# Feed-forward output projection issued in four pieces, with a per-half handoff to the residual add

A Trainium2 kernel in raw Bass, reviewed for correctness before it was run.

## The reference

~~~python
import numpy as np
import jax
import jax.numpy as jnp
def _softmax(x, axis=-1):
    return jax.nn.softmax(x, axis=axis)
def _gelu(x):
    return jax.nn.gelu(x, approximate=True)
def _silu(x):
    return jax.nn.silu(x)
def _sigmoid(x):
    return jax.nn.sigmoid(x)
def _layernorm(x, axis=-1, eps=1e-05):
    m = jnp.mean(x, axis=axis, keepdims=True)
    v = jnp.var(x, axis=axis, keepdims=True)
    return (x - m) / jnp.sqrt(v + eps)
def _scatter_add(tgt, idx, src, axis=0):
    return tgt.at[idx].add(src)
def _segment_sum(src, seg, n):
    return jax.ops.segment_sum(src, seg, n)
kernel_name = 'mk_xattn_seq_d2_seqx_r4_6e86c1'
def setup_inputs(seed: int=0):
    np.random.seed(seed)
    _w = jnp.asarray
    def _rec_inputs():
        import jax
        import jax.numpy as jnp
        _rk = jax.random.key(seed)
        x = -0.0002928 + 1 * jax.random.normal(jax.random.fold_in(_rk, 1), (8, 256, 256), jnp.float32)
        _lenS = 256 - jax.random.randint(jax.random.fold_in(_rk, 7), (8,), 0, max(1, 256 // 4) + 1, jnp.int32)
        _lenS2 = 256 - jax.random.randint(jax.random.fold_in(_rk, 8), (8,), 0, max(1, 256 // 4) + 1, jnp.int32)
        _ctx_1024P = jax.random.normal(jax.random.fold_in(_rk, 11), (8, 16, 256), jnp.float32)
        _ctx_1024c = jax.random.dirichlet(jax.random.fold_in(_rk, 511), 0.3 * jnp.ones((16,), jnp.float32), (8, 256))
        _ctx_1024t = jnp.einsum('bsk,bkd->bsd', _ctx_1024c, _ctx_1024P)
        _ctx_1024t = _ctx_1024t * jax.lax.rsqrt(jnp.mean(jnp.square(_ctx_1024t)) + 1e-12) * 0.953939
        ctx_1024 = -1.39393e-06 + 0.999914 * (_ctx_1024t + 0.3 * jax.random.normal(jax.random.fold_in(_rk, 611), (8, 256, 256), jnp.float32))
        _validS = jnp.arange(256)[None, :] < _lenS[:, None]
        _validS2 = jnp.arange(256)[None, :] < _lenS2[:, None]
        _causal = jnp.tril(jnp.ones((256, 256), dtype=bool))
        mask_Bx1xSxS2_bk0 = jnp.logical_not(jnp.broadcast_to(_validS2[:, None, None, :], (8, 1, 256, 256)))
        mask_Bx1xSxS2_bf1 = jnp.ones((8, 1, 256, 256), dtype=bool)
        mask_BxSxS2_ik1 = jnp.where(jnp.broadcast_to(_validS2[:, None, :], (8, 256, 256)), 1, 0).astype(jnp.int32)
        return (x, ctx_1024, mask_Bx1xSxS2_bk0, mask_Bx1xSxS2_bf1, mask_BxSxS2_ik1)
    x, ctx_1024, mask_Bx1xSxS2_bk0, mask_Bx1xSxS2_bf1, mask_BxSxS2_ik1 = _rec_inputs()
    def _L0_xattn_setup():
        import jax, jax.numpy as jnp
        import numpy as np
        import math
        B, L, D, H, DFF = (2, 512, 256, 16, 1024)
        def _mha(xq, xkv, Wq, bq, Wk, bk, Wv, bv, Wo, bo, mask, h):
            b, lq, d = xq.shape
            dk = d // h
            q = (xq @ Wq + bq).reshape(b, lq, h, dk).transpose(0, 2, 1, 3)
            k = (xkv @ Wk + bk).reshape(b, -1, h, dk).transpose(0, 2, 1, 3)
            v = (xkv @ Wv + bv).reshape(b, -1, h, dk).transpose(0, 2, 1, 3)
            scores = jnp.einsum('bhqd,bhkd->bhqk', q, k) / jnp.sqrt(jnp.float32(dk))
            scores = jnp.where(mask, scores, jnp.float32(-1000000000.0))
            prob = jax.nn.softmax(scores, axis=-1)
            out = jnp.einsum('bhqk,bhkd->bhqd', prob, v)
            out = out.transpose(0, 2, 1, 3).reshape(b, lq, d)
            return out @ Wo + bo
        key = jax.random.key(seed)
        ks = jax.random.split(key, 16)
        s = 0.02
        inp = {'tgt': jax.random.normal(ks[0], (B, L, D), jnp.float32), 'encoder_out': jax.random.normal(ks[1], (B, L, D), jnp.float32), 'tgt_mask': jnp.broadcast_to(jnp.tril(jnp.ones((L, L), bool)), (B, 1, L, L)), 'src_tgt_mask': jnp.ones((B, 1, L, L), bool)}
        names = ['sWq', 'sWk', 'sWv', 'sWo', 'cWq', 'cWk', 'cWv', 'cWo']
        for i, n in enumerate(names):
            inp[n] = s * jax.random.normal(ks[2 + i], (D, D), jnp.float32)
            inp['sb' + n[2] if n[0] == 's' else 'cb' + n[2]] = jnp.zeros((D,), jnp.float32)
        inp['W1'] = s * jax.random.normal(ks[10], (D, DFF), jnp.float32)
        inp['b1'] = jnp.zeros((DFF,), jnp.float32)
        inp['W2'] = s * jax.random.normal(ks[11], (DFF, D), jnp.float32)
        inp['b2'] = jnp.zeros((D,), jnp.float32)
        return inp
    _L0_xattn_all = _L0_xattn_setup()
    _L0_xattn_in = {k: v for k, v in _L0_xattn_all.items() if k in ('sWq', 'sbq', 'sWk', 'sbk', 'sWv', 'sbv', 'sWo', 'sbo', 'cWq', 'cbq', 'cWk', 'cbk', 'cWv', 'cbv', 'cWo', 'cbo', 'W1', 'b1', 'W2', 'b2')}
    del _L0_xattn_all
    def _L1_xattn_setup():
        import jax, jax.numpy as jnp
        import numpy as np
        D_MODEL = 256
        N_HEAD = 16
        D_K = D_MODEL // N_HEAD
        LN_EPS = 1e-05
        def _split_heads(x, W):
            B, S, _ = x.shape
            y = jnp.einsum('bsd,ed->bse', x, W)
            return y.reshape(B, S, N_HEAD, D_K).transpose(0, 2, 1, 3)
        key = jax.random.key(seed)
        ks = jax.random.split(key, 9)
        B, S = (4, 512)
        scale = 1.0 / np.sqrt(D_MODEL)
        return {'query': jax.random.normal(ks[0], (B, S, D_MODEL), jnp.float32), 'key': jax.random.normal(ks[1], (B, S, D_MODEL), jnp.float32), 'value': jax.random.normal(ks[2], (B, S, D_MODEL), jnp.float32), 'mask': jax.random.randint(ks[3], (B, S, S), 0, 2, jnp.int32), 'W_Q': jax.random.normal(ks[4], (D_MODEL, D_MODEL), jnp.float32) * scale, 'W_K': jax.random.normal(ks[5], (D_MODEL, D_MODEL), jnp.float32) * scale, 'W_V': jax.random.normal(ks[6], (D_MODEL, D_MODEL), jnp.float32) * scale, 'W_O': jax.random.normal(ks[7], (D_MODEL, D_MODEL), jnp.float32) * scale, 'gamma': jnp.ones((D_MODEL,), jnp.float32), 'beta': jnp.zeros((D_MODEL,), jnp.float32)}
    _L1_xattn_all = _L1_xattn_setup()
    _L1_xattn_in = {k: v for k, v in _L1_xattn_all.items() if k in ('W_Q', 'W_K', 'W_V', 'W_O', 'gamma', 'beta')}
    del _L1_xattn_all
    return {'x': x, 'ctx_1024': ctx_1024, 'mask_Bx1xSxS2_bk0': mask_Bx1xSxS2_bk0, 'mask_Bx1xSxS2_bf1': mask_Bx1xSxS2_bf1, 'mask_BxSxS2_ik1': mask_BxSxS2_ik1, 'L0_xattn_sWq': _L0_xattn_in['sWq'], 'L0_xattn_sbq': _L0_xattn_in['sbq'], 'L0_xattn_sWk': _L0_xattn_in['sWk'], 'L0_xattn_sbk': _L0_xattn_in['sbk'], 'L0_xattn_sWv': _L0_xattn_in['sWv'], 'L0_xattn_sbv': _L0_xattn_in['sbv'], 'L0_xattn_sWo': _L0_xattn_in['sWo'], 'L0_xattn_sbo': _L0_xattn_in['sbo'], 'L0_xattn_cWq': _L0_xattn_in['cWq'], 'L0_xattn_cbq': _L0_xattn_in['cbq'], 'L0_xattn_cWk': _L0_xattn_in['cWk'], 'L0_xattn_cbk': _L0_xattn_in['cbk'], 'L0_xattn_cWv': _L0_xattn_in['cWv'], 'L0_xattn_cbv': _L0_xattn_in['cbv'], 'L0_xattn_cWo': _L0_xattn_in['cWo'], 'L0_xattn_cbo': _L0_xattn_in['cbo'], 'L0_xattn_W1': _L0_xattn_in['W1'], 'L0_xattn_b1': _L0_xattn_in['b1'], 'L0_xattn_W2': _L0_xattn_in['W2'], 'L0_xattn_b2': _L0_xattn_in['b2'], 'L1_xattn_W_Q': _L1_xattn_in['W_Q'], 'L1_xattn_W_K': _L1_xattn_in['W_K'], 'L1_xattn_W_V': _L1_xattn_in['W_V'], 'L1_xattn_W_O': _L1_xattn_in['W_O'], 'L1_xattn_gamma': _L1_xattn_in['gamma'], 'L1_xattn_beta': _L1_xattn_in['beta']}
def reference(x, ctx_1024, mask_Bx1xSxS2_bk0, mask_Bx1xSxS2_bf1, mask_BxSxS2_ik1, L0_xattn_sWq, L0_xattn_sbq, L0_xattn_sWk, L0_xattn_sbk, L0_xattn_sWv, L0_xattn_sbv, L0_xattn_sWo, L0_xattn_sbo, L0_xattn_cWq, L0_xattn_cbq, L0_xattn_cWk, L0_xattn_cbk, L0_xattn_cWv, L0_xattn_cbv, L0_xattn_cWo, L0_xattn_cbo, L0_xattn_W1, L0_xattn_b1, L0_xattn_W2, L0_xattn_b2, L1_xattn_W_Q, L1_xattn_W_K, L1_xattn_W_V, L1_xattn_W_O, L1_xattn_gamma, L1_xattn_beta):
    import jax
    import jax.numpy as jnp
    def _L0_xattn_ref(tgt, encoder_out, tgt_mask, src_tgt_mask, sWq, sbq, sWk, sbk, sWv, sbv, sWo, sbo, cWq, cbq, cWk, cbk, cWv, cbv, cWo, cbo, W1, b1, W2, b2):
        import jax, jax.numpy as jnp
        import numpy as np
        import math
        B, L, D, H, DFF = (2, 512, 256, 16, 1024)
        def _mha(xq, xkv, Wq, bq, Wk, bk, Wv, bv, Wo, bo, mask, h):
            b, lq, d = xq.shape
            dk = d // h
            q = (xq @ Wq + bq).reshape(b, lq, h, dk).transpose(0, 2, 1, 3)
            k = (xkv @ Wk + bk).reshape(b, -1, h, dk).transpose(0, 2, 1, 3)
            v = (xkv @ Wv + bv).reshape(b, -1, h, dk).transpose(0, 2, 1, 3)
            scores = jnp.einsum('bhqd,bhkd->bhqk', q, k) / jnp.sqrt(jnp.float32(dk))
            scores = jnp.where(mask, scores, jnp.float32(-1000000000.0))
            prob = jax.nn.softmax(scores, axis=-1)
            out = jnp.einsum('bhqk,bhkd->bhqd', prob, v)
            out = out.transpose(0, 2, 1, 3).reshape(b, lq, d)
            return out @ Wo + bo
        x = tgt + _mha(tgt, tgt, sWq, sbq, sWk, sbk, sWv, sbv, sWo, sbo, tgt_mask, H)
        x = x + _mha(x, encoder_out, cWq, cbq, cWk, cbk, cWv, cbv, cWo, cbo, src_tgt_mask, H)
        x = x + (jax.nn.relu(x @ W1 + b1) @ W2 + b2)
        return x
    def _L1_xattn_ref(query, key, value, mask, W_Q, W_K, W_V, W_O, gamma, beta):
        import jax, jax.numpy as jnp
        import numpy as np
        D_MODEL = 256
        N_HEAD = 16
        D_K = D_MODEL // N_HEAD
        LN_EPS = 1e-05
        def _split_heads(x, W):
            B, S, _ = x.shape
            y = jnp.einsum('bsd,ed->bse', x, W)
            return y.reshape(B, S, N_HEAD, D_K).transpose(0, 2, 1, 3)
        residual = query
        B, S, _ = query.shape
        q = _split_heads(query, W_Q)
        k = _split_heads(key, W_K)
        v = _split_heads(value, W_V)
        scores = jnp.einsum('bhqd,bhkd->bhqk', q, k) / np.sqrt(D_K)
        scores = jnp.where(mask[:, None, :, :] == 1, jnp.float32(-1000000000.0), scores)
        p = jax.nn.softmax(scores, axis=-1)
        ctx = jnp.einsum('bhqk,bhkd->bhqd', p, v)
        concat = ctx.transpose(0, 2, 1, 3).reshape(B, S, D_MODEL)
        out = jnp.einsum('bsd,ed->bse', concat, W_O) + residual
        mu = jnp.mean(out, axis=-1, keepdims=True)
        var = jnp.mean((out - mu) ** 2, axis=-1, keepdims=True)
        return (out - mu) * jax.lax.rsqrt(var + LN_EPS) * gamma + beta
    x = _L0_xattn_ref(x, ctx_1024, mask_Bx1xSxS2_bk0, mask_Bx1xSxS2_bf1, L0_xattn_sWq, L0_xattn_sbq, L0_xattn_sWk, L0_xattn_sbk, L0_xattn_sWv, L0_xattn_sbv, L0_xattn_sWo, L0_xattn_sbo, L0_xattn_cWq, L0_xattn_cbq, L0_xattn_cWk, L0_xattn_cbk, L0_xattn_cWv, L0_xattn_cbv, L0_xattn_cWo, L0_xattn_cbo, L0_xattn_W1, L0_xattn_b1, L0_xattn_W2, L0_xattn_b2)
    x = _L1_xattn_ref(x, ctx_1024, ctx_1024, mask_BxSxS2_ik1, L1_xattn_W_Q, L1_xattn_W_K, L1_xattn_W_V, L1_xattn_W_O, L1_xattn_gamma, L1_xattn_beta)
    return x
_drawn_inputs = setup_inputs
def setup_inputs(seed=0):
    import zlib
    import numpy as np
    out = dict(_drawn_inputs(seed))
    spreads = {'L0_xattn_sbq': (0.0, 0.8),
     'L0_xattn_sbk': (0.0, 0.8),
     'L0_xattn_sbv': (0.0, 0.284),
     'L0_xattn_sbo': (0.0, 0.1),
     'L0_xattn_cbq': (0.0, 0.8),
     'L0_xattn_cbk': (0.0, 0.8),
     'L0_xattn_cbv': (0.0, 0.291),
     'L0_xattn_cbo': (0.0, 0.1),
     'L0_xattn_b1': (0.0, 0.1),
     'L0_xattn_b2': (0.0, 0.1),
     'L1_xattn_gamma': (1.0, 0.2),
     'L1_xattn_beta': (0.0, 0.1)}
    factors = {'L0_xattn_sWq': 8.0,
     'L0_xattn_sWk': 8.0,
     'L0_xattn_sWv': 2.746,
     'L0_xattn_cWq': 8.0,
     'L0_xattn_cWk': 8.0}
    for name, (base, spread) in spreads.items():
        noise = np.random.default_rng([zlib.crc32(name.encode()), seed]).standard_normal(out[name].shape)
        drawn = base * np.exp(spread * noise) if base else spread * noise
        out[name] = jnp.asarray(drawn.astype(out[name].dtype))
    for name, factor in factors.items():
        out[name] = (out[name] * factor).astype(out[name].dtype)
    return out
~~~

## The kernel before

This version passed the check below.

Parts that the change does not touch are left out, as marked.

~~~python
from contextlib import ExitStack
import numpy as np
import concourse.bass as bass
from concourse import mybir
P = 128
BATCH, TOKENS, WIDTH, HEADS, HIDDEN = 8, 256, 256, 16, 1024
HEAD = WIDTH // HEADS
STAGES = 3
UNITS = STAGES * BATCH
HALVES = WIDTH // P
PAIRS = HEADS // 2
PARTS = 3
HALF_ROWS = PARTS * HEAD
STACK_ROWS = 2 * HALF_ROWS
MAX_ROWS = STACK_ROWS + 4
GROUPS = 4
SHIFT = 6
WEIGH_AFTER = 5
AT = {
    "pe_turn_sums": 0, "dve_normalise": 0, "pe_turn_ctx": 3, "act_take_ctx": 4, "pe_project_out": 6,
    "dve_residual": 7, "dve_norm": 7, "pool_rstd": 8, "dve_norm_out": 9,
    "pe_hidden": (9, 10, 12, 13), "act_relu": (9, 10, 12, 13), "pe_ffn_out": 15, "dve_ffn_residual": 15,
    "pe_turn_max": 1, "act_max_hi": 1, "dve_max_lo": 1, "act_hand_over": 3,
    "dve_allow": 1, "pe_count": 2, "dve_masks": 3, "pe_q": 4, "dve_take_q": 5, "act_part_q": 6, "pool_lo_q": 7,
    "pe_k": 6, "act_take_k": 7, "act_part_k": 8, "pool_lo_k": 10, "pe_v": 8, "dve_take_v": 9,
}
SCALE = HEAD ** -0.5
BIG = 1.0e30
HUGE = 3.0e38
EPS = 1e-5
NEWTON = 3
NEWTON_OPS = 4 * NEWTON
F32 = mybir.dt.float32
F32R = mybir.dt.float32r
BF16 = mybir.dt.bfloat16
U8 = mybir.dt.uint8
I32 = mybir.dt.int32
ALU = mybir.AluOpType
ACT = mybir.ActivationFunctionType
class Unit:
    def __init__(self, n, n_min, p):
        self.n, self.p = n, p
        self.u = n * 2 + p
        self.u_min = 2 * n_min + p
        self.stage = self.u_min // BATCH
        self.valid = 0 <= self.u_min < UNITS
        self.batch = self.u - BATCH * self.stage
def reached(eng, sem, unit, per, count, back=0):
    least = per * (unit.u_min - back) + count
    if unit.u_min - back >= 0 and least > 0:
        eng.wait_ge(sem, unit.u * per + (count - per * back))
def landed(eng, sem, unit, per, back=0):
    if unit.u_min - 2 * back >= 0:
        eng.wait_ge(sem[unit.p], (unit.n - back + 1) * per)
def apart(eng, sem):
    eng.sem_inc(sem, 1)
def steps():
    def work(i):
        out = []
        for par in range(2):
            for ahead in (2, 1, 0, -1, -2):
                u = 2 * i + par + ahead
                has_stage = ahead in (2, -2) and 0 <= u < UNITS
                out.append((u // BATCH if has_stage else 0 <= u < UNITS, u >= 2))
        return out
    runs = []
    for i in range(-1, UNITS // 2 + 1):
        if runs and work(i) == work(runs[-1][0]):
            runs[-1][1] = i + 1
        else:
            runs.append([i, i + 1])
    return runs
def run_steps(eng, body):
    for first, end in steps():
# ... lines 75 to 80 left out
        if end - first == 1:
            two_steps(first)
        else:
            with eng.Fori(first, end) as i:
                two_steps(i)
def head_of(slot):
    return slot // 2 + (slot % 2) * PAIRS
def build(nc, t):
    ctx = ExitStack()
    with ctx:
        def sb(name, shape, dt=F32):
            return ctx.enter_context(nc.sbuf_tensor(name, shape, dt))
        def sem(name):
            return ctx.enter_context(nc.semaphore(name))
# ... lines 95 to 98 left out
        w = [{c: sb(f"w{c}{s}", [P, HALVES, WIDTH]) for c in "qkvo"} for s in range(STAGES)]
        w1 = sb("w1", [P, HALVES, HIDDEN])
        w2 = sb("w2", [P, HIDDEN // P, WIDTH])
        cols = sb("cols", [P, 2 * 3 * HALVES])
        zero_col = sb("zero_col", [P, HALVES])
        b1 = sb("b1", [P, HIDDEN // P])
        b2 = sb("b2", [P, HALVES])
        bv = sb("bv", [P, STAGES, WIDTH])
        gamma = sb("gamma", [P, WIDTH])
# ... lines 108 to 139 left out
        ctx_feat = sb("ctx_feat", [P, HALVES, TOKENS])
        res = two("res", [P, HALVES, TOKENS])
        hid = sb("hid", [P, HIDDEN // P, TOKENS])
        stats = sb("stats", [P, HALVES, 6])
        aggr = sb("aggr", [P, HALVES, 2])
# ... lines 145 to 148 left out
        def bank(name):
            return ctx.enter_context(nc.psum_tensor(name, [P, 512], F32))
# ... lines 151 to 153 left out
        ps_o = bank("ps_o")
        ps_d = [bank(f"ps_d{i}") for i in range(2)]
        x_wait = nc.dram_tensor("x_wait", [UNITS, WIDTH, TOKENS], F32).ap()
        q_img = nc.dram_tensor("q_img", [2, 2, PARTS, HEAD, PAIRS, TOKENS], F32).ap()
        k_img = nc.dram_tensor("k_img", [2, 2, PARTS, HEAD, PAIRS, TOKENS], F32).ap()
        m_img = nc.dram_tensor("m_img", [2, 2, 2, PAIRS, TOKENS], F32).ap()
# ... lines 160 to 167 left out
        sums_turned, ctx_turned, o_mm = sem("sums_turned"), sem("ctx_turned"), sem("o_mm")
        hid_mm, ffn_mm = sem("hid_mm"), sem("ffn_mm")
        allow_set, some_set, none_set, big_set = sem("allow_set"), sem("some_set"), sem("none_set"), sem("big_set")
        bias_a_set, bias_set, q_out, v_out = sem("bias_a_set"), sem("bias_set"), sem("q_out"), sem("v_out")
        max_set, m_lo, rcp_set, normed = sem("max_set"), sem("m_lo"), sem("rcp_set"), sem("normed")
        y_set, y_set2, z_set, handed_v = sem("y_set"), sem("y_set2"), sem("z_set"), sem("handed_v")
        d_done, ln_stats, ln_aggr, ln_gamma, ln_out = (
            sem("d_done"), sem("ln_stats"), sem("ln_aggr"), sem("ln_gamma"), sem("ln_out"))
# ... lines 176 to 180 left out
        CONSTS = 4 * STAGES + 2 + 1 + 2 + 2 + 2 + 1 + 1
        def col(stage, which):
            if stage == 2:
                return zero_col
# ... lines 185 to 190 left out
        def _(sp):
# ... lines 192 to 194 left out
            sp.dma_start(w1[:], feat(t["w1"])).then_inc(const_in, 16)
            sp.dma_start(w2[:], feat(t["w2"])).then_inc(const_in, 16)
            sp.dma_start(cols[:], t["cols"]).then_inc(const_in, 16)
            sp.dma_start(b1[:], t["b1"]).then_inc(const_in, 16)
            sp.dma_start(b2[:], t["b2"]).then_inc(const_in, 16)
            for s in range(2):
                sp.dma_start(bv[:, s, :], t[f"bv{s}"].broadcast_to([P, WIDTH])).then_inc(const_in, 16)
# ... lines 202 to 205 left out
            def load(a):
# ... lines 207 to 209 left out
                apart(sp, sp_passed)
                x_in = t["x"][a.batch] if a.stage == 0 else x_wait[a.u]
                if a.stage > 0:
                    landed(sp, stored, a, 16, back=BATCH // 2)
# ... lines 214 to 221 left out
            def write_stacks(a):
# ... lines 223 to 226 left out
                for parts, img, order, done in ((q_parts, q_img, (0, 0, 1), q_lo), (k_parts, k_img, (0, 1, 0), k_lo)):
                    reached(sp, done, a, 1, 1)
                    apart(sp, sp_passed)
                    for c, part in enumerate(order):
                        dst = img[a.p, :, c].rearrange("t r j q -> j r t q")
                        for t_ in range(HALVES):
                            sp.dma_start(dst[:, :, t_, :], parts[:, part, t_, :].bitcast(F32)).then_inc(img_written[a.p], 16)
            def read_stacks(a, g):
                landed(sp, img_written, a, 16 * 12)
# ... lines 236 to 260 left out
            def load_res(d):
                landed(sp, stored, d, 16, back=1)
                apart(sp, sp_passed)
                x_in = t["x"][d.batch] if d.stage == 0 else x_wait[d.u]
                sp.dma_start(res[d.p][:], feat(x_in)).then_inc(res_ready[d.p], 16)
            def store(d):
                if d.stage == 2:
                    eng_out = t["out"][d.batch].rearrange("(t p) e -> p t e", p=P)
                    sp.wait_ge(ln_out, d.batch + 1)
                    apart(sp, sp_passed)
                    sp.dma_start(eng_out, res[d.p][:]).then_inc(stored[d.p], 16)
                else:
                    reached(sp, d_done, d, 1, 1)
                    apart(sp, sp_passed)
                    sp.dma_start(feat(x_wait[d.u + BATCH]), res[d.p][:]
                                 ).then_inc(stored[d.p], 16)
            def step(a, b, c, c_before, d):
# ... lines 278 to 295 left out
        def _(pe):
            mm = nc.tensor.matmul
            def count_keys(a):
                reached(pe, allow_set, a, 2, 1)
                reached(pe, v_out, a, 1, 1, back=1)
                reached(pe, m_lo, a, 1, 1, back=2)
                for k in range(HALVES):
                    mm(ps_a[:, 0:TOKENS], ones[:], allow[:, 0, k, :], start=(k == 0), stop=(k == HALVES - 1))
                for q in range(HALVES):
                    for k in range(HALVES):
                        last = mm(ps_a[:, TOKENS + 2 * q:TOKENS + 2 * q + 2], allow[:, 0, k, q * P:(q + 1) * P],
                                  ones[:, 0:2], start=(k == 0), stop=(k == HALVES - 1))
                last.then_inc(count_mm, 1)
            def project(weights, moving, done):
                for m in range(HALVES):
                    for k in range(HALVES):
                        last = mm(ps_a[:, m * TOKENS:(m + 1) * TOKENS], weights[:, k, m * P:(m + 1) * P],
                                  moving[:, k, :], start=(k == 0), stop=(k == HALVES - 1))
                last.then_inc(done, 1)
            def project_q(a):
                landed(pe, in_ready, a, 64)
                reached(pe, some_set, a, 1, 1)
                reached(pe, big_set, a, 1, 1)
                project(w[a.stage]["q"], xq[a.p], q_mm)
            def project_k(a):
                reached(pe, q_out, a, 2, 2)
                project(w[a.stage]["k"], xkv[a.p], k_mm)
            def project_v(a):
                reached(pe, k_out, a, 2, 2)
                for m in range(HALVES):
                    for k in range(HALVES):
                        last = mm(ps_a[:, m * WIDTH:(m + 1) * WIDTH], xkv[a.p][:, k, m * P:(m + 1) * P],
                                  w[a.stage]["v"][:, k, :], start=(k == 0), stop=(k == HALVES - 1))
                last.then_inc(v_mm, 1)
            def scores(b, slot):
                if slot % 8 == 0:
# ... lines 332 to 335 left out
                for q in range(HALVES):
                    last = mm(ps_s[slot % 2][:, q * TOKENS:(q + 1) * TOKENS],
                              q_stack[b.p][0:STACK_ROWS, slot // 2, q * P:(q + 1) * P],
                              k_stack[b.p][0:STACK_ROWS, head_of(slot), :], start=True, stop=True)
                last.then_inc(s_mm, 1)
            def turn_max(c):
                reached(pe, max_set, c, 2 * HEADS, 2 * HEADS)
# ... lines 343 to 345 left out
                for q in range(HALVES):
                    last = nc.tensor.transpose(ps_a[0:HEADS, q * P:(q + 1) * P], mx[c.p][:, q, :], ident[:])
                last.then_inc(m_turned, 1)
            def scores_less_max(c, slot):
                if slot == 0:
# ... lines 351 to 353 left out
                if slot < 1:
                    reached(pe, exp_done, c, HEADS, HEADS + slot - 1, back=1)
                mm(ps_t[slot % 2][:], ident16[:], bias_c[c.p][:], start=True, stop=False, skip_group_check=True)
                for k in range(HALVES):
                    last = mm(ps_t[slot % 2][:, k * TOKENS:(k + 1) * TOKENS],
                              k_stack[c.p][0:MAX_ROWS, head_of(slot), k * P:(k + 1) * P],
                              q_stack[c.p][0:MAX_ROWS, slot // 2, :], start=False, stop=(k == HALVES - 1),
                              skip_group_check=True)
                last.then_inc(t_mm, 1)
            def weigh_values(c, g):
                reached(pe, exp_done, c, HEADS, 4 * g + 4)
# ... lines 365 to 368 left out
                for k in range(HALVES):
                    for j in range(4):
                        last = mm(ps_o[32 * j:32 * j + 32, (g % 2) * TOKENS:(g % 2 + 1) * TOKENS],
                                  v_c[c.p][:, k, 4 * g + j, :], probs[:, g % 2, j, k * TOKENS:(k + 1) * TOKENS],
                                  start=(k == 0), stop=(k == HALVES - 1), tile_position=(0, 32 * j))
                last.then_inc(pv_mm, 1)
            def turn_sums(d):
                reached(pe, sums_out, d, 2, 2)
                reached(pe, d_done, d, 1, 1, back=1)
                for q in range(HALVES):
                    for g in range(GROUPS):
                        last = nc.tensor.transpose(ps_d[q][:, g * P:(g + 1) * P],
                                                   sums[d.p][:, g, q * P:(q + 1) * P], ident[:])
                last.then_inc(sums_turned, 1)
            def turn_ctx(d):
                reached(pe, normed, d, 2, 2)
                for f in range(HALVES):
                    for q in range(HALVES):
                        last = nc.tensor.transpose(ps_d[0][:, f * TOKENS + q * P:f * TOKENS + (q + 1) * P],
                                                   ctx_tok[:, q, f * P:(f + 1) * P], ident[:])
                last.then_inc(ctx_turned, 1)
            def project_out(d):
                reached(pe, ctx_out, d, 1, 1)
                wo = w[d.stage]["o"]
                if d.stage < 2:
                    for m in range(HALVES):
                        for k in range(HALVES):
                            last = mm(ps_d[1][:, m * TOKENS:(m + 1) * TOKENS], wo[:, k, m * P:(m + 1) * P],
                                      ctx_feat[:, k, :], start=(k == 0), stop=(k == HALVES - 1))
                else:
                    landed(pe, res_ready, d, 16)
                    for m in range(HALVES):
                        for k in range(HALVES):
                            mm(ps_d[1][:, m * WIDTH:(m + 1) * WIDTH], ctx_feat[:, k, m * P:(m + 1) * P],
                               wo[:, k, :], start=(k == 0), stop=False, skip_group_check=True)
                        for k in range(HALVES):
                            last = mm(ps_d[1][:, m * WIDTH + k * P:m * WIDTH + (k + 1) * P],
                                      res[d.p][:, k, m * P:(m + 1) * P], ident[:], start=False,
                                      stop=(k == HALVES - 1), skip_group_check=True)
                last.then_inc(o_mm, 1)
            def hidden(d, m2):
                if m2 == 0:
                    pe.wait_ge(y_set, (d.batch + 1) * 2)
                elif m2 > 1:
                    pe.wait_ge(relu_done, d.batch * 8 + 2 * (m2 - 1))
                for m in range(2):
                    for k in range(HALVES):
                        o = (2 * m2 + m) * P
                        last = mm(ps_d[m2 % 2][:, m * TOKENS:(m + 1) * TOKENS], w1[:, k, o:o + P],
                                  res[d.p][:, k, :], start=(k == 0), stop=(k == HALVES - 1))
                last.then_inc(hid_mm, 1)
            def ffn_out(d):
                pe.wait_ge(relu_done, (d.batch + 1) * 8)
                for m in range(HALVES):
                    for k in range(HIDDEN // P):
                        last = mm(ps_d[0][:, m * TOKENS:(m + 1) * TOKENS], w2[:, k, m * P:(m + 1) * P],
                                  hid[:, k, :], start=(k == 0), stop=(k == HIDDEN // P - 1))
                last.then_inc(ffn_mm, 1)
            def step(a, b, c, c_before, d):
                for k in range(HEADS):
                    if d.valid and k == AT["pe_turn_sums"]:
                        turn_sums(d)
                    if c.valid and k == AT["pe_turn_max"]:
                        turn_max(c)
                    if a.valid and k == AT["pe_count"]:
                        count_keys(a)
                    if a.valid and k == AT["pe_q"]:
                        project_q(a)
                    if a.valid and k == AT["pe_k"]:
                        project_k(a)
                    if a.valid and k == AT["pe_v"]:
                        project_v(a)
                    if b.valid:
                        scores(b, k)
                    if k < SHIFT and c_before.valid:
                        scores_less_max(c_before, k + HEADS - SHIFT)
                    if k >= SHIFT and c.valid:
                        scores_less_max(c, k - SHIFT)
                    for g in range(GROUPS):
                        at = SHIFT + 4 * g + WEIGH_AFTER
                        of = c if at < HEADS else c_before
                        if of.valid and k == at % HEADS:
                            weigh_values(of, g)
                    if d.valid and k == AT["pe_turn_ctx"]:
                        turn_ctx(d)
                    if d.valid and k == AT["pe_project_out"]:
                        project_out(d)
                    if d.valid and d.stage == 1:
                        for m2 in range(4):
                            if k == AT["pe_hidden"][m2]:
                                hidden(d, m2)
                        if k == AT["pe_ffn_out"]:
                            ffn_out(d)
            pe.wait_ge(const_in, 16 * CONSTS)
            pe.wait_ge(const_set, 5)
            pe.wait_ge(const_set2, 5)
            run_steps(pe, step)
        @block.vector
        def _(dve):
            nc.vector.memset(zero_col[:], 0.0).then_inc(const_set, 1)
            nc.vector.memset(ones[:], 1.0).then_inc(const_set, 1)
            nc.vector.memset(bv[:, 2, :], 0.0).then_inc(const_set, 1)
            for p in range(2):
                nc.vector.memset(v_c[p][:, :, :, HEAD:32], 1.0).then_inc(const_set, 1)
            for p in range(2):
                nc.vector.memset(k_stack[p][0:STACK_ROWS].bitcast(F32), 0.0).then_inc(const_set2, 1)
            dve.wait_ge(const_in, 16 * CONSTS)
            for p in range(2):
                nc.vector.tensor_copy(k_stack[p][STACK_ROWS:P],
                                      max_sign[STACK_ROWS:P, :, None].broadcast_to([P - STACK_ROWS, HEADS, TOKENS])
                                      ).then_inc(const_set2, 1)
            nc.vector.tensor_copy(ident16[:], ident[:]).then_inc(const_set2, 1)
            dve.wait_ge(const_set, 5)
            def set_allow(a):
                landed(dve, in_ready, a, 64)
                reached(dve, count_mm, a, 1, 1, back=1)
                reached(dve, bias_a_set, a, 1, 1, back=1)
                reached(dve, bias_set, a, 2, 2, back=1)
                raw, blocked = (raw32, 1.0) if a.stage == 2 else (raw8, 0.0)
                for o in range(2):
                    nc.vector.tensor_scalar(allow[:, o], raw[a.p][:, o], blocked, None,
                                            ALU.not_equal).then_inc(allow_set, 1)
            def set_masks(a):
                reached(dve, count_mm, a, 1, 1)
                reached(dve, q_out, a, 2, 2, back=1)
                reached(dve, bias_a_set, a, 1, 1, back=1)
# ... lines 495 to 498 left out
                reached(dve, some_set, a, 1, 1)
                nc.vector.tensor_scalar(none[:], some[:], -1.0, 1.0, ALU.mult, ALU.add).then_inc(none_set, 1)
                reached(dve, big_set, a, 1, 1)
                reached(dve, allow_set, a, 2, 2)
# ... lines 503 to 510 left out
                reached(dve, seen_set, a, 1, 1)
                nc.vector.tensor_scalar(bias_a[a.p][:], seen[:], BIG, -BIG, ALU.mult, ALU.add
                                        ).then_inc(bias_a_set, 1)
            def take_q(a):
                reached(dve, q_mm, a, 1, 1)
                reached(dve, q_lo, a, 1, 1, back=1)
                for m in range(HALVES):
                    nc.vector.scalar_tensor_tensor(out=qf[:, m], in0=ps_a[:, m * TOKENS:(m + 1) * TOKENS],
                                                   scalar=col(a.stage, "q")[:, m:m + 1], in1=some[:],
                                                   op0=ALU.add, op1=ALU.mult).then_inc(q_out, 1)
            def take_v(a):
                reached(dve, v_mm, a, 1, 1)
                reached(dve, handed, a, 2, 2, back=2)
                nc.vector.tensor_tensor(v_a[a.p][:], ps_a[:].rearrange("p (m e) -> p m e", m=HALVES),
                                        bv[:, a.stage:a.stage + 1, :].broadcast_to([P, HALVES, WIDTH]),
                                        ALU.add).then_inc(v_out, 1)
            def row_max(b, slot):
                reached(dve, s_mm, b, HEADS, slot + 1)
# ... lines 529 to 533 left out
                for q in range(HALVES):
                    at = ps_s[slot % 2][:, q * TOKENS:(q + 1) * TOKENS]
                    nc.vector.tensor_tensor_reduce(at, at, bias[b.p][:, q], 1.0, -HUGE, ALU.add, ALU.max,
                                                   mx[b.p][:, q, h:h + 1]).then_inc(max_set, 1)
            def max_lo(c):
                reached(dve, m_hi, c, 1, 1)
                nc.vector.tensor_tensor(m_parts[:, 1], ps_a[0:HEADS, 0:TOKENS], m_parts[:, 0].bitcast(F32),
                                        ALU.subtract).then_inc(m_lo, 1)
            def normalise(d):
                reached(dve, sums_turned, d, 1, 1)
                reached(dve, normed, d, 2, 2, back=1)
                for q in range(HALVES):
                    of = ps_d[q][:].rearrange("p (s c) -> p s c", c=32)
                    nc.vector.reciprocal(rcp[:, q], of[:, :, HEAD]).then_inc(rcp_set, 1)
                reached(dve, ctx_turned, d, 1, 1, back=1)
                for q in range(HALVES):
                    reached(dve, rcp_set, d, 2, q + 1)
                    of = ps_d[q][:].rearrange("p (j t c) -> p j t c", t=2, c=32)
                    to = ctx_tok[:, q].rearrange("p (t j r) -> p j t r", t=2, r=HEAD)
                    by = rcp[:, q].rearrange("p (j t) -> p j t", t=2)
                    nc.vector.tensor_tensor(to, of[:, :, :, 0:HEAD],
                                            by[:, :, :, None].broadcast_to([P, PAIRS, 2, HEAD]),
                                            ALU.mult).then_inc(normed, 1)
            def residual(d):
                reached(dve, o_mm, d, 1, 1)
                landed(dve, res_ready, d, 16)
                for m in range(HALVES):
                    out = nc.vector.scalar_tensor_tensor(out=res[d.p][:, m], in0=ps_d[1][:, m * TOKENS:(m + 1) * TOKENS],
                                                         scalar=col(d.stage, "o")[:, m:m + 1], in1=res[d.p][:, m],
                                                         op0=ALU.add, op1=ALU.add)
                    if d.stage == 1:
                        out.then_inc(y_set, 1)
                    elif m == HALVES - 1:
                        out.then_inc(d_done, 1)
                    else:
                        out.then_inc(y_set2, 1)
            def ffn_residual(d):
                dve.wait_ge(ffn_mm, d.batch + 1)
                dve.wait_ge(y_set, (d.batch + 1) * 2)
                for m in range(HALVES):
                    out = nc.vector.scalar_tensor_tensor(out=res[d.p][:, m], in0=ps_d[0][:, m * TOKENS:(m + 1) * TOKENS],
                                                         scalar=b2[:, m:m + 1], in1=res[d.p][:, m],
                                                         op0=ALU.add, op1=ALU.add)
                    out.then_inc(d_done if m == HALVES - 1 else z_set, 1)
            def norm(d):
                reached(dve, o_mm, d, 1, 1)
                for m in range(HALVES):
                    nc.vector.bn_stats(stats[:, m], ps_d[1][:, m * WIDTH:(m + 1) * WIDTH]).then_inc(ln_stats, 1)
                for m in range(HALVES):
                    dve.wait_ge(ln_stats, d.batch * 2 + (m + 1))
                    apart(dve, dve_passed)
                    nc.vector.bn_aggr(aggr[:, m], stats[:, m]).then_inc(ln_aggr, 1)
                dve.wait_ge(ln_aggr, (d.batch + 1) * 2)
                nc.vector.tensor_scalar(var_eps[:], aggr[:, :, 1], EPS, None, ALU.add).then_inc(guess, 1)
                dve.wait_ge(guess, d.batch * 3 + 1)
                nc.vector.tensor_scalar(guess_bits[:], var_eps[:].bitcast(I32), 1, None,
                                        ALU.logical_shift_right).then_inc(guess, 1)
                dve.wait_ge(guess, d.batch * 3 + 2)
                nc.vector.tensor_scalar(rstd[:, 0].bitcast(I32), guess_bits[:], -1.0, float(0x5F3759DF),
                                        ALU.mult, ALU.add).then_inc(guess, 1)
            def norm_out(d):
                dve.wait_ge(rstd_set, (d.batch + 1) * NEWTON_OPS)
                landed(dve, res_ready, d, 16)
                for m in range(HALVES):
                    out = nc.vector.tensor_scalar(res[d.p][:, m], ps_d[1][:, m * WIDTH:(m + 1) * WIDTH],
                                                  aggr[:, m, 0:1], rstd[:, NEWTON % 2, m:m + 1], ALU.subtract, ALU.mult)
                    out.then_inc(d_done if m == HALVES - 1 else z_set, 1)
                reached(dve, d_done, d, 1, 1)
                dve.wait_ge(z_set, BATCH + d.batch + 1)
                nc.vector.tensor_tensor(res[d.p][:], res[d.p][:], gamma[:, None, :].broadcast_to([P, HALVES, WIDTH]),
                                        ALU.mult).then_inc(ln_gamma, 1)
                dve.wait_ge(ln_gamma, d.batch + 1)
                nc.vector.tensor_tensor(res[d.p][:], res[d.p][:], beta[:, None, :].broadcast_to([P, HALVES, WIDTH]),
                                        ALU.add).then_inc(ln_out, 1)
            def step(a, b, c, c_before, d):
                for k in range(HEADS):
                    if d.valid and k == AT["dve_normalise"]:
                        normalise(d)
                    if a.valid and k == AT["dve_allow"]:
                        set_allow(a)
                    if c.valid and k == AT["dve_max_lo"]:
                        max_lo(c)
                    if a.valid and k == AT["dve_masks"]:
                        set_masks(a)
                    if a.valid and k == AT["dve_take_q"]:
                        take_q(a)
                    if a.valid and k == AT["dve_take_v"]:
                        take_v(a)
                    if b.valid:
                        row_max(b, k)
                    if d.valid and d.stage < 2 and k == AT["dve_residual"]:
                        residual(d)
                    if d.valid and d.stage == 2 and k == AT["dve_norm"]:
                        norm(d)
                    if d.valid and d.stage == 2 and k == AT["dve_norm_out"]:
                        norm_out(d)
                    if d.valid and d.stage == 1 and k == AT["dve_ffn_residual"]:
                        ffn_residual(d)
            run_steps(dve, step)
        @block.scalar
        def _(act):
            def take_k(a):
                reached(act, k_mm, a, 1, 1)
                reached(act, k_lo, a, 1, 1, back=1)
                for m in range(HALVES):
                    nc.scalar.activation(kf[:, m], ps_a[:, m * TOKENS:(m + 1) * TOKENS], ACT.Identity,
                                         bias=col(a.stage, "k")[:, m:m + 1]).then_inc(k_out, 1)
            def written_before(a):
                if a.u_min >= 1:
                    before = Unit(a.n - (1 - a.p), (a.u_min - 1) // 2, 1 - a.p)
                    landed(act, img_written, before, 16 * 12)
            def part_q(a):
                reached(act, q_out, a, 2, 2)
                written_before(a)
                nc.scalar.copy(q_parts[:, 0], qf[:]).then_inc(q_hi, 1)
            def part_k(a):
                reached(act, k_out, a, 2, 2)
                nc.scalar.copy(k_parts[:, 0], kf[:]).then_inc(k_hi, 1)
            def max_hi(c):
                reached(act, m_turned, c, 1, 1)
                if c.u_min >= 1:
                    before = Unit(c.n - (1 - c.p), (c.u_min - 1) // 2, 1 - c.p)
                    landed(act, m_written, before, 32)
                nc.scalar.copy(m_parts[:, 0], ps_a[0:HEADS, 0:TOKENS]).then_inc(m_hi, 1)
            def hand_over(c):
                reached(act, pv_mm, c, GROUPS, GROUPS, back=2)
                reached(act, v_out, c, 1, 1)
                reached(act, bias_a_set, c, 1, 1)
                for t_ in range(2):
                    src = v_a[c.p][:, :, t_ * P:(t_ + 1) * P].rearrange("p m (j r) -> p m j r", r=HEAD)
                    dst = v_c[c.p][:].rearrange("p m (j t) c -> p t m j c", t=2)[:, t_, :, :, 0:HEAD]
                    out = nc.scalar.copy(dst, src)
                    if t_ == 0:
                        out.then_inc(handed_v, 1)
                    else:
                        out.then_inc(handed, 1)
                reached(act, t_mm, c, HEADS, HEADS, back=2)
# ... lines 671 to 685 left out
            def take_ctx(d):
                reached(act, ctx_turned, d, 1, 1)
                reached(act, o_mm, d, 1, 1, back=1)
                nc.scalar.copy(ctx_feat[:], ps_d[0][:].rearrange("p (t q) -> p t q", t=HALVES)).then_inc(ctx_out, 1)
            def relu(d, m2):
                act.wait_ge(hid_mm, d.batch * 4 + (m2 + 1))
                for m in range(2):
                    nc.scalar.activation(hid[:, 2 * m2 + m], ps_d[m2 % 2][:, m * TOKENS:(m + 1) * TOKENS], ACT.Relu,
                                         bias=b1[:, 2 * m2 + m:2 * m2 + m + 1]).then_inc(relu_done, 1)
            def step(a, b, c, c_before, d):
                for k in range(HEADS):
# ... lines 697 to 710 left out
                    for half in range(2):
                        at = SHIFT + 8 * half + 4 + WEIGH_AFTER + 1
                        of = c if at < HEADS else c_before
                        if of.valid and k == at % HEADS:
                            take_sums(of, half)
                    if d.valid and k == AT["act_take_ctx"]:
                        take_ctx(d)
                    if d.valid and d.stage == 1:
                        for m2 in range(4):
                            if k == AT["act_relu"][m2]:
                                relu(d, m2)
            act.wait_ge(const_in, 16 * CONSTS)
# ... lines 723 to 725 left out
        def _(pool):
# ... lines 727 to 734 left out
            def rstd_of(d):
                pool.wait_ge(guess, (d.batch + 1) * 3)
                for i in range(NEWTON):
                    now, new = rstd[:, i % 2], rstd[:, (i + 1) % 2]
                    done = d.batch * NEWTON_OPS + 4 * i
                    nc.gpsimd.tensor_tensor(newton[:, 0], now, now, ALU.mult).then_inc(rstd_set, 1)
                    pool.wait_ge(rstd_set, done + 1)
                    nc.gpsimd.tensor_tensor(newton[:, 1], newton[:, 0], var_eps[:], ALU.mult).then_inc(rstd_set, 1)
                    pool.wait_ge(rstd_set, done + 2)
                    apart(pool, pool_passed)
                    nc.gpsimd.tensor_scalar(newton[:, 2], newton[:, 1], -0.5, 1.5, ALU.mult, ALU.add
                                            ).then_inc(rstd_set, 1)
                    pool.wait_ge(rstd_set, done + 3)
                    nc.gpsimd.tensor_tensor(new, newton[:, 2], now, ALU.mult).then_inc(rstd_set, 1)
                    pool.wait_ge(rstd_set, done + 4)
            def step(a, b, c, c_before, d):
                for k in range(HEADS):
                    if a.valid and k == AT["pool_lo_q"]:
                        lo_q(a)
                    if a.valid and k == AT["pool_lo_k"]:
                        lo_k(a)
                    if d.valid and d.stage == 2 and k == AT["pool_rstd"]:
                        rstd_of(d)
            run_steps(pool, step)
_OUT = ("out", (BATCH, TOKENS, WIDTH))
def kernel(**inputs):
# ... lines 761 to 769 left out
    ins = {
# ... lines 771 to 774 left out
        "mask2": both(a["mask_BxSxS2_ik1"]),
        "w1": a["L0_xattn_W1"], "w2": a["L0_xattn_W2"],
        "b1": columns(a["L0_xattn_b1"]), "b2": columns(a["L0_xattn_b2"]),
        "bv0": a["L0_xattn_sbv"][None], "bv1": a["L0_xattn_cbv"][None],
        "gamma": a["L1_xattn_gamma"][None], "beta": a["L1_xattn_beta"][None],
# ... lines 780 to 792 left out
    for name, v in ins.items():
        v = np.ascontiguousarray(v)
        arrays[f"in_{name}"] = v
        tensors[name] = nc.dram_tensor(f"in_{name}", v.shape, mybir.dt.from_np(v.dtype), kind="ExternalInput").ap()
    tensors["out"] = nc.dram_tensor("out", _OUT[1], F32, kind="ExternalOutput").ap()
# ... lines 798 to 800 left out
~~~

## The change

The second feed-forward matmul of the cross-attention stage is cut into four pieces of four matmuls, issued at slots 14 and 15 instead of in one block of sixteen, so that attention work can sit between them on the tensor engine. `ffn_mm` is now incremented once per output half. The vector engine can then add bias and residual to the first half as soon as its eight matmuls finish, while the second half is still being accumulated, which shortens the tail of the step.

~~~diff
--- before.py
+++ after.py
@@ -18,9 +18,9 @@
 WEIGH_AFTER = 5
 AT = {
     "pe_turn_sums": 0, "dve_normalise": 0, "pe_turn_ctx": 3, "act_take_ctx": 4, "pe_project_out": 6,
     "dve_residual": 7, "dve_norm": 7, "pool_rstd": 8, "dve_norm_out": 9,
-    "pe_hidden": (9, 10, 12, 13), "act_relu": (9, 10, 12, 13), "pe_ffn_out": 15, "dve_ffn_residual": 15,
+    "pe_hidden": (9, 10, 12, 13), "act_relu": (9, 10, 12, 13), "pe_ffn_out": (14, 15, 15, 15), "dve_ffn_residual": (15, 15),
     "pe_turn_max": 1, "act_max_hi": 1, "dve_max_lo": 1, "act_hand_over": 3,
     "dve_allow": 1, "pe_count": 2, "dve_masks": 3, "pe_q": 4, "dve_take_q": 5, "act_part_q": 6, "pool_lo_q": 7,
     "pe_k": 6, "act_take_k": 7, "act_part_k": 8, "pool_lo_k": 10, "pe_v": 8, "dve_take_v": 9,
 }
@@ -416,15 +416,17 @@
                         o = (2 * m2 + m) * P
                         last = mm(ps_d[m2 % 2][:, m * TOKENS:(m + 1) * TOKENS], w1[:, k, o:o + P],
                                   res[d.p][:, k, :], start=(k == 0), stop=(k == HALVES - 1))
                 last.then_inc(hid_mm, 1)
-            def ffn_out(d):
-                pe.wait_ge(relu_done, (d.batch + 1) * 8)
-                for m in range(HALVES):
-                    for k in range(HIDDEN // P):
-                        last = mm(ps_d[0][:, m * TOKENS:(m + 1) * TOKENS], w2[:, k, m * P:(m + 1) * P],
-                                  hid[:, k, :], start=(k == 0), stop=(k == HIDDEN // P - 1))
-                last.then_inc(ffn_mm, 1)
+            def ffn_out(d, piece):
+                m, part = divmod(piece, 2)
+                if piece == 0:
+                    pe.wait_ge(relu_done, (d.batch + 1) * 8)
+                for k in range(4 * part, 4 * part + 4):
+                    last = mm(ps_d[0][:, m * TOKENS:(m + 1) * TOKENS], w2[:, k, m * P:(m + 1) * P],
+                              hid[:, k, :], start=(k == 0), stop=(k == HIDDEN // P - 1))
+                if part == 1:
+                    last.then_inc(ffn_mm, 1)
             def step(a, b, c, c_before, d):
                 for k in range(HEADS):
                     if d.valid and k == AT["pe_turn_sums"]:
                         turn_sums(d)
@@ -456,10 +458,11 @@
                     if d.valid and d.stage == 1:
                         for m2 in range(4):
                             if k == AT["pe_hidden"][m2]:
                                 hidden(d, m2)
-                        if k == AT["pe_ffn_out"]:
-                            ffn_out(d)
+                        for piece in range(4):
+                            if k == AT["pe_ffn_out"][piece]:
+                                ffn_out(d, piece)
             pe.wait_ge(const_in, 16 * CONSTS)
             pe.wait_ge(const_set, 5)
             pe.wait_ge(const_set2, 5)
             run_steps(pe, step)
@@ -566,16 +569,16 @@
                     elif m == HALVES - 1:
                         out.then_inc(d_done, 1)
                     else:
                         out.then_inc(y_set2, 1)
-            def ffn_residual(d):
-                dve.wait_ge(ffn_mm, d.batch + 1)
-                dve.wait_ge(y_set, (d.batch + 1) * 2)
-                for m in range(HALVES):
-                    out = nc.vector.scalar_tensor_tensor(out=res[d.p][:, m], in0=ps_d[0][:, m * TOKENS:(m + 1) * TOKENS],
-                                                         scalar=b2[:, m:m + 1], in1=res[d.p][:, m],
-                                                         op0=ALU.add, op1=ALU.add)
-                    out.then_inc(d_done if m == HALVES - 1 else z_set, 1)
+            def ffn_residual(d, m):
+                dve.wait_ge(ffn_mm, d.batch * 2 + (m + 1))
+                if m == 0:
+                    dve.wait_ge(y_set, (d.batch + 1) * 2)
+                out = nc.vector.scalar_tensor_tensor(out=res[d.p][:, m], in0=ps_d[0][:, m * TOKENS:(m + 1) * TOKENS],
+                                                     scalar=b2[:, m:m + 1], in1=res[d.p][:, m],
+                                                     op0=ALU.add, op1=ALU.add)
+                out.then_inc(d_done if m == HALVES - 1 else z_set, 1)
             def norm(d):
                 reached(dve, o_mm, d, 1, 1)
                 for m in range(HALVES):
                     nc.vector.bn_stats(stats[:, m], ps_d[1][:, m * WIDTH:(m + 1) * WIDTH]).then_inc(ln_stats, 1)
@@ -626,10 +629,11 @@
                     if d.valid and d.stage == 2 and k == AT["dve_norm"]:
                         norm(d)
                     if d.valid and d.stage == 2 and k == AT["dve_norm_out"]:
                         norm_out(d)
-                    if d.valid and d.stage == 1 and k == AT["dve_ffn_residual"]:
-                        ffn_residual(d)
+                    for m in range(HALVES):
+                        if d.valid and d.stage == 1 and k == AT["dve_ffn_residual"][m]:
+                            ffn_residual(d, m)
             run_steps(dve, step)
         @block.scalar
         def _(act):
             def take_k(a):
~~~

## The check

The check is the build for the chip, then a run in the instruction-level simulator with its race detector on. The run must end, and the outputs must be finite and agree with the reference within bounds. The ways it can end:

A. it passes
B. a data race: two accesses to the same memory (SBUF, PSUM or DRAM) that nothing orders, a PSUM bank conflict among them
C. a semaphore race: a wait that different increments can meet, or an increment or clear that is not ordered with a wait and can change what the wait sees
D. deadlock or hang: instructions wait on each other for ever, whether the build finds the cycle, the simulator stops, or the run times out
E. NaN or inf turns up in an output or on the way
F. wrong values: finite, but they differ from the reference by more than the check allows
G. a read of memory that was never written or still holds another tile's data, or an access out of bounds
H. the build refuses the kernel: no space, an operand or instruction that the hardware rules do not allow, or a check of the builder such as low-precision accumulation
I. the chip stops the program with an error

## The review, before the run

**PSUM bank `ps_d[0]`: PE against DVE (least trust).** `bank` allocates `[P, 512]` F32, which is 2 KiB per partition and so exactly one bank. Half m=0 of the FFN output takes columns 0:256 and half m=1 takes columns 256:512 of that same bank, on all 128 partitions.

Previously `ffn_mm` rose once, after the last of the 16 matmuls. DVE therefore read the bank only when PE had finished with it.

Now piece 1 ends with `if part == 1: last.then_inc(ffn_mm, 1)`, and PE goes straight on to pieces 2 and 3 at the same slot 15. DVE enters on `dve.wait_ge(ffn_mm, d.batch * 2 + (m + 1))`. For batch 0 and m=0 that is `ffn_mm >= 1`.

From there DVE's read of `ps_d[0][:, 0:256]` and PE's eight writes to `ps_d[0][:, 256:512]` have no edge between them. The only wait in `ffn_out` is on `relu_done`, at piece 0. The overlap is real in time as well: eight 256-column matmuls follow the increment, and DVE needs only one semaphore hop to start.

The bytes are disjoint, but the bank and all four quadrants are shared. The Trainium skill's PSUM page says two engines on one bank and quadrant collide even at disjoint columns, and that such accesses must be guarded by bank rather than by address.

The visible code elsewhere keeps this rule:
- `project` increments once after both halves.
- `hidden` increments once for both m and waits for the relu two blocks back before reusing a bank.
- `project_k` waits for both `q_out` increments.
- `row_max` waits for both q halves of a `ps_s` bank.

No visible line in the old version leaves PE writing a bank that another engine is reading.

**`ffn_mm` counts.** There are two increments per stage-1 unit and eight batches, 16 in total. The waits are 2b+1 and 2b+2. Only PE increments, in program order, so no foreign increment can meet a wait. Safe.

**`z_set` and `d_done`.** Still one each per unit: m=0 gives `z_set` and m=1 gives `d_done`. `norm_out`'s `BATCH + d.batch + 1` still holds. The next `turn_sums` waits for `d_done`, which follows the DVE read of m=1. Safe.

**`res[d.p]`.** DVE overwrites half 0 after `ffn_mm >= 2b+1`. By then every `hidden` matmul that read `res` has completed, since it is earlier in PE order. The `y_set` wait at m=0 covers both halves on the in-order DVE queue. Safe.

**`hid`.** Pieces 2 and 3 still read it after the first increment. The next relu waits for a later `hid_mm`, which PE issues after these pieces. Safe.

**Accumulation flags.** `divmod(piece, 2)` gives (m, part) = (0,0), (0,1), (1,0), (1,1), with k 0–3 then 4–7. `start` falls at k=0 and `stop` at k=7, each once per half. Between pieces 0 and 1 PE writes only `ps_s`, `ps_t` and `ps_o`, so the open group is not cleared. The `start` of m=1 clears bits over the whole bank, but half 0 is complete and its data stays. The sums run in the same order, so numerics are unchanged.

**Deadlock.** Piece 0 at slot 14 waits for relu 3, which ACT reaches at slot 13 and which needs PE only up to `hidden` at slot 13. PE waits for no DVE work inside the pieces. DVE at slot 15 issues m=0 then m=1, and both increments arrive. No cycle.

**Shapes and build.** The operand slices are the old ones. `d.batch * 2` is an expression form already used in loop bodies. No new tile is allocated.

The one suspicion no line closes is the unordered read and write of one PSUM bank. A pass would require a detector that compares byte ranges only.

A 0.20, B 0.73, C 0.02, D 0.01, E 0.005, F 0.01, G 0.01, H 0.01, I 0.005

Forecast: B

## The result

The version failed with a data race.

~~~text
PsumBankConflict: PSUM bank conflict (core 0): DVE READ(ps_d0) and the earlier PE WRITE(ps_d0) both use PSUM bank 6, partitions 0-31, and nothing orders them: the earlier instruction is PE instruction #1662 and engine DVE is only synchronized with PE instructions through #1654. Two engines may not access one 2048-byte PSUM bank within the same 32-partition quadrant at the same time, reads included and whether or not their bytes overlap (here partitions 0-127 on PE and 0-127 on DVE): the bank is one single-ported RAM per partition and the hardware does not arbitrate. On trn2 the NEFF runs to completion and NRT reports TRAINIUM_NC_ERROR_TYPE_PSUM_COLLISION (NRT_EXEC_COMPLETED_WITH_ERR, code 1004), a colliding read can return corrupted data and a colliding Activation or DVE write is mostly dropped; measured for every pairing of a PE write, an Activation read or write and a DVE read or write in one block, clean across quadrants and across banks. Order the two with a semaphore wait, or put them on different banks. (neuron-cc's scheduler fences such pairs, in a pass concourse does not run; Tile serializes the accesses to each PSUM bank.)
Prior Instruction I-3825 :  PE Matmult out=[dt.float32@ps_d0_set+256:[[512, 128], [1, 256]]] in=[dt.float32@hid_set+1792:[[2048, 128], [1, 256]], dt.float32@w2_set+1920:[[2048, 128], [1, 128]]] start_tensor_calc=False stop_tensor_calc=True tile_size=(128, 128) tile_position=(0, 0)  update:S[ffn_mm]++1
Current Instruction I-7294 : DVE TensorScalarPtr wait:S[y_set]>=R[DVE_tmp_7291] out=[dt.float32@res0_set:[[512, 128], [1, 256]]] in=[dt.float32@ps_d0_set:[[512, 128], [1, 256]], dt.float32@b2_set:[[2, 128], [1, 1]], dt.float32@res0_set:[[512, 128], [1, 256]]] op0=AluOpType.add reverse0=False op1=AluOpType.add reverse1=False apply_transpose=False is_tensor_scalar_addr=False is_scalar_tensor_tensor=True is_tensor_tensor_scan=False negate_second_output=False  update:S[z_set]++1
~~~

## The repair

A later version passed the same check. Against the failing version:

~~~diff
--- before.py
+++ after.py
@@ -416,19 +416,19 @@
                         o = (2 * m2 + m) * P
                         last = mm(ps_d[m2 % 2][:, m * TOKENS:(m + 1) * TOKENS], w1[:, k, o:o + P],
                                   res[d.p][:, k, :], start=(k == 0), stop=(k == HALVES - 1))
                 last.then_inc(hid_mm, 1)
             def ffn_out(d, piece):
                 m, part = divmod(piece, 2)
                 if piece == 0:
                     pe.wait_ge(relu_done, (d.batch + 1) * 8)
                 for k in range(4 * part, 4 * part + 4):
-                    last = mm(ps_d[0][:, m * TOKENS:(m + 1) * TOKENS], w2[:, k, m * P:(m + 1) * P],
+                    last = mm(ps_d[m][:, 0:TOKENS], w2[:, k, m * P:(m + 1) * P],
                               hid[:, k, :], start=(k == 0), stop=(k == HIDDEN // P - 1))
                 if part == 1:
                     last.then_inc(ffn_mm, 1)
             def step(a, b, c, c_before, d):
                 for k in range(HEADS):
                     if d.valid and k == AT["pe_turn_sums"]:
                         turn_sums(d)
                     if c.valid and k == AT["pe_turn_max"]:
                         turn_max(c)
@@ -568,19 +568,19 @@
                         out.then_inc(y_set, 1)
                     elif m == HALVES - 1:
                         out.then_inc(d_done, 1)
                     else:
                         out.then_inc(y_set2, 1)
             def ffn_residual(d, m):
                 dve.wait_ge(ffn_mm, d.batch * 2 + (m + 1))
                 if m == 0:
                     dve.wait_ge(y_set, (d.batch + 1) * 2)
-                out = nc.vector.scalar_tensor_tensor(out=res[d.p][:, m], in0=ps_d[0][:, m * TOKENS:(m + 1) * TOKENS],
+                out = nc.vector.scalar_tensor_tensor(out=res[d.p][:, m], in0=ps_d[m][:, 0:TOKENS],
                                                      scalar=b2[:, m:m + 1], in1=res[d.p][:, m],
                                                      op0=ALU.add, op1=ALU.add)
                 out.then_inc(d_done if m == HALVES - 1 else z_set, 1)
             def norm(d):
                 reached(dve, o_mm, d, 1, 1)
                 for m in range(HALVES):
                     nc.vector.bn_stats(stats[:, m], ps_d[1][:, m * WIDTH:(m + 1) * WIDTH]).then_inc(ln_stats, 1)
                 for m in range(HALVES):
                     dve.wait_ge(ln_stats, d.batch * 2 + (m + 1))
~~~

## Which parts matter

Each of these was run through the same check:

- only the part of the repair at lines 425 to 425 (from `last = mm(ps_d[0][:, m * TOKENS:(m + 1) * TOKENS], w2[:, k, m * P:(m +`) of the failing version: gave wrong values ("output 0 (8, 256, 256): relative error 2.227e-01 (under 2e-2 is asked for); farthest at (2, 41, 229): 1.6772300004959106 for -0.33356207609176636")
- only the part of the repair at lines 577 to 577 (from `out = nc.vector.scalar_tensor_tensor(out=res[d.p][:, m], in0=ps_d[0][:`) of the failing version: failed with a data race, as before

## Why

The conflict comes from splitting one handoff into two while both halves stay in one PSUM bank. `ps_d[0]` comes from `bank`, which allocates `[P, 512]` of F32. That is 2 KiB per partition, exactly one bank. Half m=0 fills columns 0:256 and half m=1 fills columns 256:512, across all 128 partitions.

Before the change, `last.then_inc(ffn_mm, 1)` came once, after all sixteen matmuls. A DVE wait on `ffn_mm` therefore covered every PE write to the bank.

After the change, `if part == 1: last.then_inc(ffn_mm, 1)` fires after the first half. `ffn_residual(d, 0)` waits for PE only with `dve.wait_ge(ffn_mm, d.batch * 2 + (m + 1))`, which is 2b+1; its other wait, on `y_set`, is for DVE's own increments. PE then issues pieces 2 and 3 into `ps_d[0][:, 256:512]` with no wait for DVE.

The message can be read off exactly. The prior instruction writes `ps_d0_set+256`, so m=1. It reads `hid_set+1792` = 7·256 and `w2_set+1920` = 7·256+128, so k=7. It is the last matmul of piece 3.

The current instruction reads `ps_d0_set` at offset 0, writes `res0_set` at offset 0 and increments `z_set`, so it is the m=0 residual of a unit with p=0.

DVE is synchronized with PE through #1654 and the conflicting write is #1662. The eight instructions from #1655 to #1662 match the eight matmuls of pieces 2 and 3. #1654 is then the last matmul of piece 1, whose increment DVE waited for. Pieces 1, 2 and 3 all sit at slot 15 with no wait between them, so this count fits.

The bytes do not overlap. The bank and the quadrants do, and the message says that is enough.

The repair has two one-line parts, and the runs separate their jobs.

- **Line 425, the writer, `mm(ps_d[m][:, 0:TOKENS], ...)`.** This part alone ended the race report and gave wrong values instead. While DVE reads m=0 from `ps_d[0]`, PE now writes the other bank. The m=1 residual still reads `ps_d[0][:, 256:512]`, which this version no longer fills with FFN output. By the code, the last write there is `hidden(d, 2)` with m=1, so DVE adds pre-activation hidden values to half of the residual. The wrong result is shown by the run; what the stale bytes are is read from the code.
- **Line 577, the reader, `in0=ps_d[m][:, 0:TOKENS]`.** This part alone failed with the race as before, since PE still writes half 1 into the bank from which DVE reads half 0. Its job is to make the reader follow the data.

Together they cure the fault rather than hide it, because the two concurrent accesses land in two separate banks. Using `ps_d[1]` for half 1 is safe. Its previous reader, relu 3, is covered by `pe.wait_ge(relu_done, (d.batch + 1) * 8)` at piece 0. The next `turn_sums` waits for `d_done`, which the m=1 residual increments.

The doubled `ffn_mm` counts, the slot table and the `start`/`stop` flags are unchanged by the repair and passed with it. Waiting for 2b+2 before the m=0 residual would also order the pair, at the cost of the overlap (not run).

The evidence does not settle whether the two accesses overlapped in time. The checker objects to missing order, and it names the PE write as the earlier access. The failing unit has p=0, and counting PE's matmuls and transposes up to #1662 makes it unit 8, batch 0.

## On a chip

The fault can show on a chip if the DVE read falls while PE is still writing half 1. The Trainium skill's PSUM page reports, measured on trn2, that a PE write and a VectorE read on one bank and quadrant raise `PSUM_COLLISION` (status 1004) even at disjoint columns, and that colliding reads mostly return wrong data. Whether the timing of this kernel brings the two together on a chip is not shown.

## The review in hindsight

The review named the cause and the letter. The deciding step was to size the bank from `[P, 512]` F32, see that both halves share it, and then ask what orders PE's second half against DVE's first: "have no edge between them". It also set the change beside `project` and `hidden`, which increment once after both halves.

One claim went further than the code allows: "The overlap is real in time as well", resting on "DVE needs only one semaphore hop to start". In DVE's `step`, `row_max(b, k)` comes before `ffn_residual` at slot 15. With d.stage equal to 1, b is three units ahead of d and still valid. DVE may therefore still be working on scores while PE finishes pieces 2 and 3. The fault does not need that claim, because the message turns on synchronization only through #1654.

## What to carry to other kernels

When one completion signal is split into several so that a reader can start early, list what the producer still writes after each partial signal, and compare by PSUM bank and 32-partition quadrant, not by columns. Two column halves in the same quadrants of one 2 KiB bank must not be read by one engine while another still writes the other half. Check whether each half has its own bank or the signal comes after the last write, and who else reads or writes the banks used. When a result moves to another bank, change writer and reader together: here the writer alone traded the race for wrong values, and the reader alone left the race in place.
